# A change to a kernel

A Trainium2 kernel in raw Bass. Each change is traced through the code before it is run; then its result is given, and at the end why.

## The inputs

The reference program's inputs, by name, type and shape:

~~~text
L0_attn_a_x: float32 [2, 1024, 256]
L0_attn_a_Wq: float32 [256, 256]
L0_attn_a_Wk: float32 [256, 16]
L0_attn_a_Wv: float32 [256, 16]
L0_attn_a_Wo: float32 [256, 256]
L0_attn_a_bo: float32 [256]
L0_attn_b_wq: float32 [2048, 256]
L0_attn_b_wk: float32 [512, 256]
L0_attn_b_wv: float32 [512, 256]
L0_attn_b_wo: float32 [256, 2048]
L0_attn_b_q_norm_w: float32 [128]
L0_attn_b_k_norm_w: float32 [128]
L0_ffn_gate_W_packed: int32 [2048, 128]
L0_ffn_gate_scales: float32 [2048, 8]
L0_ffn_up_W_packed: int32 [2048, 128]
L0_ffn_up_scales: float32 [2048, 8]
L0_ffn_down_W_packed: int32 [256, 1024]
L0_ffn_down_scales: float32 [256, 64]
~~~

## The kernel

This version passes the check below. Parts that the changes do not touch are left out, as marked.

~~~python
import concourse.bass as bass
from concourse import mybir
from concourse.alu_op_type import AluOpType as ALU
from contextlib import ExitStack
F32 = mybir.dt.float32
F32R = mybir.dt.float32r
BF16 = mybir.dt.bfloat16
I32 = mybir.dt.int32
ACT = mybir.ActivationFunctionType
AX = mybir.AxisListType
P = 128
E = 256
B, T = 2, 1024
TILES = B * T // P
TB = T // P
CT = 4
CHUNKS = TILES // CT
C = CT * P
HA, DA = 16, 16
QKV = E + 2 * DA
QUADS = HA // 4
HB, KVB, DB = 16, 4, 128
# ... lines 23 to 25 left out
LN_EPS, RMS_EPS = 1e-5, 1e-6
RSQRT_SEED = float(0x5F3759DF)
POOL_CONST = 19
MAXES = [(i, h, 2) for i in range(CT) for h in (0, 2)] + [(i, h, 1) for i in range(CT, TB) for h in range(4)]
STEPS = CT + TB
# ... lines 31 to 36 stand in the diff
    def at(self, base):
        self.base, self.k = base, 0
    def link(self, ins):
        self.k += 1
        ins.then_inc(self.sem, 1)
        self.eng.wait_ge(self.sem, self.base + self.k)
def build(nc, x, Wq, Wk, Wv, Wo, bo, wq, wk, wv, wo, qw, kw, gW, gS, uW, uS, dW, dS, cos, sin, out, stop=9, dbg=None):
    ctx = ExitStack()
    with ctx:
        def sb(name, shape, dt, stack=ctx):
            return stack.enter_context(nc.sbuf_tensor(name, shape, dt))
        sems = {}
        def sem(name):
# ... lines 50 to 56 stand in the diff
        wul = sb("wul", [P, 2, MLP], F32R)
        ident = sb("ident", [P, P], F32)
        identb = sb("identb", [P, P], BF16)
        causal = sb("causal", [P, P], BF16)
        causalT = sb("causalT", [P, P], BF16)
        window = sb("window", [P, 3, E], BF16)
# ... lines 63 to 66 left out
        mean = sb("mean", [P, TILES], F32)
        rstd = sb("rstd", [P, TILES], F32)
# ... lines 69 to 73 left out
        mid = ExitStack()
# ... lines 75 to 81 left out
        mid = ExitStack()
# ... lines 83 to 87 left out
        mid = ExitStack()
# ... lines 89 to 113 left out
        mid = ExitStack()
# ... lines 115 to 122 left out
        mid = ExitStack()
        xT1 = sb("xT1", [P, 2, 2, P], F32, mid)
        qk = sb("qk", [P, 20, DB], F32, mid)
        rot = sb("rot", [P, 20, DB], F32, mid)
        qTb = sb("qTb", [P, HB, P], F32, mid)
        kTb = sb("kTb", [P, 2, KVB, P], F32, mid)
# ... lines 129 to 136 stand in the diff
        mid.close()
        s2.close()
        s.close()
        mid = ExitStack()
        tabs = sb("tabs", [P, 4, TB, DB], F32, mid)
        PT = sb("PT", [P, 2, C], F32, mid)
        vb = sb("vb", [P, 2, C], F32, mid)
        oT = sb("oT", [P, HB, P], F32, mid)
# ... lines 145 to 147 left out
        woT = wTb[:, 6144:10240].rearrange("p (h n) -> p h n", h=HB)
        ps = ctx.enter_context(nc.psum_tensor("ps", [P, 8, 512], F32))
        TP = [ps[:, 0, :], ps[:, 1, :]]
# ... lines 151 to 158 left out
        def w_psum(i, n):
            return TP[n % 2] if i < 2 else TP[n % 2].rearrange("p (a e) -> p a e", a=2)
        block = ctx.enter_context(nc.Block())
        @block.sync
        def _(sp):
            sp.dma_start(wqr[:, :, :], wq.rearrange("(h p) k -> p h k", p=P)).then_inc(sem("wq_in"), 16)
# ... lines 165 to 171 stand in the diff
            for i, (w, sc) in enumerate([(gW, gS), (uW, uS)]):
                sp.dma_start(raw[i][:, :].rearrange("p (t c) -> p t c", c=E),
                             w.rearrange("(t p r) c -> p t (r c)", p=P, r=2)).then_inc(sem(f"raw{i}_in"), 16)
                sp.dma_start(scl[i][:, :].rearrange("p (t c) -> p t c", c=16),
                             sc.rearrange("(t p r) c -> p t (r c)", p=P, r=2)).then_inc(sem(f"raw{i}_in"), 16)
            sp.dma_start(raw[2][:, :].rearrange("p (u c) -> p u c", u=2),
                         dW.rearrange("(u p) c -> p u c", u=2)).then_inc(sem("raw2_in"), 16)
            sp.dma_start(scl[2][:, :].rearrange("p (u c) -> p u c", u=2),
                         dS.rearrange("(u p) c -> p u c", u=2)).then_inc(sem("raw2_in"), 16)
            sp.wait_ge(sem("lo_ready"), 24)
            sp.dma_start(wd_keep[:, 0:NT * E], wdh[:, :, :].rearrange("p a b -> p (a b)").bitcast(F32)).then_inc(sem("wd_kept"), 16)
            sp.dma_start(wd_keep[:, NT * E:], wdl[:, :, :].rearrange("p a b -> p (a b)").bitcast(F32)).then_inc(sem("wd_kept"), 16)
            sp.dma_start(sa[:, :, 0:E], Wq.rearrange("(p r) n -> p r n", r=2)).then_inc(sem("wa_in"), 16)
            sp.dma_start(sa[:, :, E:E + DA], Wk.rearrange("(p r) n -> p r n", r=2)).then_inc(sem("wa_in"), 16)
            sp.dma_start(sa[:, :, E + DA:], Wv.rearrange("(p r) n -> p r n", r=2)).then_inc(sem("wa_in"), 16)
            sp.dma_start(so[:, :, :], Wo.rearrange("(p r) n -> p r n", r=2)).then_inc(sem("wa_in"), 16)
            sp.dma_start(bob[:, :], bo.rearrange("(a n) -> a n", a=1).broadcast_to([P, E])).then_inc(sem("wa_in"), 16)
            if stop >= 3:
                sp.wait_ge(sem("x_updated"), 16)
                sp.dma_start(wTb[:, :], wb_keep).then_inc(sem("wb_back"), 16)
                sp.wait_ge(sem("x_updated"), 16 + 2 * CHUNKS)
                for n in range(2):
                    sp.dma_start(tabs[:, n, :, 0:64], cos.rearrange("(t p) d -> p t d", p=P)).then_inc(sem("tab_in"), 16)
                    sp.dma_start(tabs[:, n, :, 64:128], sin.rearrange("(t p) d -> p t d", p=P)).then_inc(sem("tab_in"), 16)
# ... lines 196 to 209 stand in the diff
                sp.dma_start(out[b, a * C:(a + 1) * C, :].rearrange("(t p) e -> p t e", p=P),
                             X[:, c * CT:(c + 1) * CT, :]).then_inc(sem("out_written"), 16)
            sp.wait_ge(sem("out_written"), 16 * CHUNKS)
        @block.gpsimd
        def _(pool):
            def diagonal(m):
                pool.memset(m, 0.0).then_inc(sem("pool"), 1)
                pool.wait_ge(sem("pool"), diagonal.n + 1)
                pool.affine_select(out=m, in_=m, compare_op=ALU.not_equal, fill=1.0, base=0,
# ... lines 219 to 234 left out
            pool.memset(window[:, 1, P:E], BIG).then_inc(sem("pool"), 1)
# ... lines 236 to 239 left out
            if stop >= 1:
                pool.wait_ge(sem("wa_in"), 80)
                for b in range(B):
                    pool.wait_ge(sem("ln_ready"), 2 * (b + 1))
                    v = X[:, b * TB:(b + 1) * TB, :]
                    pool.tensor_tensor(v, v, bob[:, :].rearrange("p (a e) -> p a e", a=1).broadcast_to([P, TB, E]),
                                       ALU.add).then_inc(sem("bias_added"), 1)
            if stop >= 3:
                with pool.Fori(0, CHUNKS) as c:
                    for k in range(4 * CT):
                        pool.wait_ge(sem("rcb"), c * 4 * CT + k + 1)
                        v = prb[:, k % 2, :, :]
                        pool.tensor_tensor(v, v, rcb[:, k % 2, :].rearrange("p (h d) -> p h d", d=1).broadcast_to([P, 4, E]),
                                           ALU.mult).then_inc(sem("p_final"), 1)
        @block.scalar
        def _(act):
            def copy(o, i, s):
                act.activation(o, i, ACT.Copy).then_inc(sem(s), 1)
# ... lines 258 to 317 left out
            def ffn(f):
                n0 = CHUNKS + f * (CHUNKS + 1)
                split_chunk(n0, 0)
                with act.Fori(0, CHUNKS // 2) as i:
                    g = (i + f * 2) * 2 * NT
                    for st in range(2 * NT):
                        k, t = divmod(st, NT)
                        if st == NT + 2:
                            output(f, i, 0)
                        act.wait_ge(sem("gate_mm"), g + st + 1)
                        if st >= 2:
                            act.wait_ge(sem("prod"), g + st - 1)
                        act.activation(gel[:, st % 2, :], ps[:, 2 + st % 2, :], ACT.Gelu_apprx_tanh).then_inc(sem("gelu"), 1)
                        act.wait_ge(sem("prod"), g + st + 1)
                        if st >= 3:
                            act.wait_ge(sem("down_mm"), g + st - 2)
                        copy(inh[:, st % 3, :], prod[:, st % 2, :], "in_hi")
                        if t == FFN_SPLIT:
                            split_chunk(2 * i + (n0 + k + 1), 1 - k)
                    output(f, i, 1)
            def output(f, i, k):
                c = (i + f * 2) * 2 + k
                act.wait_ge(sem("down_mm"), (c + 1) * NT)
                act.wait_ge(sem("y_tp"), c * 2)
                copy(yT[:, :, :], ps[:, 6:8, :], "y_ready")
            if stop >= 2:
                ffn(0)
            if stop >= 3:
# ... lines 346 to 356 stand in the diff
                    h = 4 * (n - 1) if n else HB
# ... lines 358 to 410 stand in the diff
        def _(dve):
            ch = Chain(dve, sem("dve"))
            def rsqrt(y, v, t, out=None):
                ch.link(dve.tensor_scalar(t.bitcast(I32), v.bitcast(I32), 1, None, ALU.logical_shift_right))
                ch.link(dve.tensor_scalar(y.bitcast(I32), t.bitcast(I32), -1.0, RSQRT_SEED, ALU.mult, ALU.add))
                for n in range(3):
                    ch.link(dve.tensor_tensor(t, y, y, ALU.mult))
                    ch.link(dve.scalar_tensor_tensor(out=t, in0=t, scalar=-0.5, in1=v, op0=ALU.mult, op1=ALU.mult))
                    ch.link(dve.scalar_tensor_tensor(out=out if n == 2 and out is not None else y,
                                                     in0=t, scalar=1.5, in1=y, op0=ALU.add, op1=ALU.mult))
            LN_LINKS = 3 + RSQRT_LINKS
            def moments(c):
                dve.memset(ryy[:, :], 0.0)
                for t in range(CT):
                    last = dve.bn_stats(stats[:, t, :], X[:, c * CT + t, :])
                ch.link(last)
                dve.memset(rtmp[:, :], 0.0)
                for t in range(CT):
                    last = dve.bn_aggr(mv[:, t, :], stats[:, t, :])
                ch.link(last)
                dve.tensor_scalar(mean[:, bass.ds(c * CT, CT)], mv[:, :, 0], 1.0, None, ALU.mult)
                ch.link(dve.tensor_scalar(var[:, :], mv[:, :, 1], LN_EPS, None, ALU.add))
                rsqrt(ryy[:, :], var[:, :], rtmp[:, :], out=rstd[:, bass.ds(c * CT, CT)])
# ... lines 434 to 440 left out
            def split_x(n, hi, lo):
                for r in range(2):
                    dve.wait_ge(sem("xT_hi"), 2 * n + r + 1)
                    dve.tensor_tensor(lo[:, r, :], TP[r], hi[:, r, :].bitcast(F32), ALU.subtract).then_inc(sem("xT_lo"), 1)
            for i in range(3):
                dve.wait_ge(sem(f"raw{i}_in"), 32)
                for nib in range(2):
# ... lines 448 to 463 left out
                    dve.scalar_tensor_tensor(out=deq[nib][:, :], in0=val[:, :], scalar=-0.25, in1=sgn[:, :],
                                             op0=ALU.mult, op1=ALU.mult).then_inc(sem("deq"), 1)
# ... lines 466 to 471 left out
            base = ch.k
            assert base == 30
            if stop >= 1:
                dve.wait_ge(sem("x_in"), 16)
# ... lines 476 to 486 left out
                with dve.Fori(0, B) as b:
# ... lines 488 to 504 left out
                    dve.tensor_copy(vpad[:, :, 0:DA], qkv[:, :, E + DA:]).then_inc(sem("kv_pad"), 1)
                    with dve.Fori(0, QUADS) as qd:
# ... lines 507 to 510 left out
                        src = qkv[:, :, bass.ds(qd * 64, 64)].rearrange("p t (h d) -> p t h d", h=4)
# ... lines 512 to 517 left out
                        for n, (i, h0, nh) in enumerate(MAXES):
                            w = (i + 1) * P
                            dve.wait_ge(sem("s_mm"), u * len(MAXES) + n + 1)
                            bank = 2 + 2 * (n % 2)
# ... lines 522 to 532 left out
                        for cc in range(2):
# ... lines 534 to 537 left out
                            dve.tensor_tensor(
                                att[:, cc * CT:(cc + 1) * CT, bass.ds(qd * 64, 64)].rearrange("p t (h d) -> p t h d", h=4),
                                o[:, :, :, 0:DA], rec[:, :, :].rearrange("p t (h d) -> p t h d", d=1).broadcast_to([P, CT, 4, DA]),
                                ALU.mult).then_inc(sem("att"), 1)
                        assert ch.k == PER_Q, ch.k
                    for a in range(2):
                        for r in range(2):
                            dve.wait_ge(sem("att_hi"), b * 4 + a * 2 + r + 1)
                            dve.tensor_tensor(xTl1[:, r, :], TP[r], xTh1[:, r, :].bitcast(F32), ALU.subtract).then_inc(sem("att_lo"), 1)
                        if a == 0:
                            dve.wait_ge(sem("bias_added"), b + 1)
                        for t in range(CT):
                            xt = X[:, b * TB + a * CT + t, :]
                            dve.wait_ge(sem("oproj_mm"), b * TB + a * CT + t + 1)
                            dve.tensor_tensor(xt, xt, ps[:, 6 + t % 2, 0:E], ALU.add).then_inc(sem("x_updated"), 1)
                        dve.wait_ge(sem("x_updated"), b * TB + (a + 1) * CT)
# ... lines 554 to 556 left out
                dve.wait_ge(sem("x_updated"), TILES)
            def ffn(f, chain, updated, moments_too):
                n0 = CHUNKS + f * (CHUNKS + 1)
                def split_chunk(n, buf):
                    for r in range(2):
                        dve.wait_ge(sem("xT_hi"), 2 * n + r + 1)
                        dve.tensor_tensor(xTl2[:, buf, r, :], TP[r], xTh2[:, buf, r, :].bitcast(F32), ALU.subtract)\
                           .then_inc(sem("xT_lo"), 1)
                normalise(n0, 0)
                split_chunk(n0, 0)
                with dve.Fori(0, CHUNKS // 2) as i:
                    ch.at(chain + i * (2 * LN_LINKS))
                    g = (i + f * 2) * 2 * NT
                    def residual(k):
                        for m in range(2):
                            dve.wait_ge(sem("y_tp"), ((i + f * 2) * 2 + k) * 2 + m + 1)
                            xt = X[:, bass.ds(i * 2 * CT + (k * CT + 2 * m), 2), :]
                            dve.tensor_tensor(xt, xt, TP[m].rearrange("p (t e) -> p t e", t=2), ALU.add).then_inc(sem("x_updated"), 1)
                    for st in range(2 * NT):
                        k, t = divmod(st, NT)
                        dve.wait_ge(sem("gelu"), g + st + 1)
                        dve.wait_ge(sem("up_mm"), g + st + 1)
                        dve.tensor_tensor(prod[:, st % 2, :], gel[:, st % 2, :], ps[:, 4 + st % 2, :], ALU.mult)\
                           .then_inc(sem("prod"), 1)
                        dve.wait_ge(sem("in_hi"), g + st + 1)
                        dve.tensor_tensor(inl[:, st % 3, :], prod[:, st % 2, :], inh[:, st % 3, :].bitcast(F32), ALU.subtract)\
                           .then_inc(sem("in_lo"), 1)
                        if st == NT + 3:
                            residual(0)
                        if moments_too and st == NT + 4:
                            dve.wait_ge(sem("x_updated"), updated + i * 4 + 2)
                            moments(i * 2)
                        if t == FFN_NORM:
                            dve.wait_ge(sem("x_updated"), updated + i * 4 + 2 * k)
                            normalise(2 * i + (n0 + k + 1), (i * 2 + (k + 1)) % CHUNKS)
                        if t == FFN_SPLIT:
                            split_chunk(2 * i + (n0 + k + 1), 1 - k)
                    residual(1)
                    dve.wait_ge(sem("x_updated"), updated + i * 4 + 4)
                    if moments_too:
                        moments(i * 2 + 1)
# ... lines 598 to 600 left out
            if stop >= 3:
                dve.wait_ge(sem("tab_in"), 96)
                ch.at(base)
                cs = [tabs[:, n, :, 0:64] for n in range(2)]
                ws = [vb[:, 0, n * DB:(n + 1) * DB].rearrange("p (a d) -> p a d", a=1) for n in range(2)]
                for n in (1, 0):
                    w1, w2 = (ws[n][:, :, k * 64:(k + 1) * 64].broadcast_to([P, TB, 64]) for k in range(2))
                    co, si = tabs[:, 0, :, 0:64], tabs[:, 0, :, 64:128]
                    A, Bt = tabs[:, 2 * n, :, :], tabs[:, 2 * n + 1, :, :]
                    if n == 0:
                        co, si = tabs[:, 1, :, 0:64], tabs[:, 1, :, 64:128]
                    ch.link(dve.tensor_tensor(A[:, :, 0:64], co, w1, ALU.mult))
                    ch.link(dve.tensor_tensor(A[:, :, 64:128], co, w2, ALU.mult))
                    ch.link(dve.scalar_tensor_tensor(out=Bt[:, :, 0:64], in0=si, scalar=-1.0, in1=w2, op0=ALU.mult, op1=ALU.mult))
# ... lines 615 to 624 stand in the diff
                                      ALU.subtract, ALU.mult).then_inc(sem("xn1_ready"), 1)
                def squares(m, n):
                    dve.wait_ge(sem("proj_out"), m * 6 + n + 1)
# ... lines 628 to 670 stand in the diff
                        t = c * CT + u
                        m = c * CT + (u + 1)
# ... lines 673 to 721 stand in the diff
                return pe.transpose(o, i, ident[:, :])
            pe.wait_ge(sem("pool"), POOL_CONST)
            for n in range(20):
                if n == 0:
# ... lines 726 to 732 left out
                for k in range(4):
                    if n < 8:
                        r, h = n // 4, (n % 4) * 4 + k
                        src = wqr[:, h, r::2]
                    elif n < 12:
                        r, m = divmod(n - 8, 2)
                        src = wkvr[:, m, k, r::2]
                    else:
                        h, m = (n - 12) * 2 + k // 2, k % 2
                        src = wor[:, m, h, :]
                    last = tp(TP[n % 2][:, k * P:(k + 1) * P], src)
                last.then_inc(sem("wb_tp"), 1)
            for i in range(3):
                for nib in range(2):
                    pe.wait_ge(sem("deq"), i * 2 + nib + 1)
                    for k in range(4):
# ... lines 749 to 753 left out
                        for m in range(4):
                            if i < 2:
                                src = deq[nib][:, (4 * k + m) * P:(4 * k + m + 1) * P]
                            else:
                                t2, hh = 2 * k + m // 2, m % 2
                                src = deq[nib][:, hh * 1024 + t2 * P:hh * 1024 + (t2 + 1) * P]
# ... lines 760 to 771 left out
            if stop >= 1:
                pe.wait_ge(sem("wa_lo"), 2)
                with pe.Fori(0, B) as b:
                    for a in range(2):
# ... lines 776 to 781 left out
                        for t in range(CT):
                            if a == 0 and t < 2:
                                pe.wait_ge(sem("x_updated"), b * TB)
# ... lines 785 to 796 left out
                    with pe.Fori(0, QUADS) as qd:
# ... lines 798 to 808 left out
                        for n, (i, h0, nh) in enumerate(MAXES):
                            bank = 2 + 2 * (n % 2)
# ... lines 811 to 835 left out
                        def pv(step):
# ... lines 837 to 841 left out
                            for h in range(4):
                                last = pe.matmul(ps[32 * h:32 * h + 32, 6 + cc, w0:C], vpad[:, j, :],
                                                 prob[:, step % 2, h, 0:C - w0], start=j == 0, stop=j >= CT * cc,
                                                 skip_group_check=True)
# ... lines 846 to 851 left out
                        for step in range(STEPS):
                            cc, j = (0, step) if step < CT else (1, step - CT)
                            w0 = P * max(0, j - CT * cc)
                            for v in range(2):
# ... lines 856 to 858 left out
                                for h in range(2):
# ... lines 860 to 863 left out
                                    if diag:
                                        last = pe.matmul(bk[:, 0:P], identb[:, :], causalT[:, :], start=False, stop=True,
                                                         skip_group_check=True)
# ... lines 867 to 874 left out
                    for a in range(2):
# ... lines 876 to 882 left out
                        for t in range(CT):
                            n = a * CT + t
                            if n >= 2:
                                pe.wait_ge(sem("x_updated"), b * TB + n - 1)
# ... lines 887 to 891 left out
            def ffn(f, updated):
                n0 = CHUNKS + f * (CHUNKS + 1)
                transpose_x(n0, None, None)
                with pe.Fori(0, CHUNKS // 2) as i:
# ... lines 896 to 920 left out
                    for st in range(2 * NT + 2):
# ... lines 922 to 933 left out
                        if st < 2 * NT and t == FFN_TP:
                            pe.wait_ge(sem("x_updated"), updated + i * 4 + 2 * k)
                            transpose_x(2 * i + (n0 + 1 + k), None, None)
                    pe.wait_ge(sem("xT_lo"), (2 * i + (n0 + 3)) * 2)
                    output(1)
            if stop >= 2:
                pe.wait_ge(sem("x_updated"), TILES)
                ffn(0, TILES)
# ... lines 942 to 984 stand in the diff
                                          start=True, stop=False)
# ... lines 986 to 1034 stand in the diff
          "L0_ffn_down_W_packed", "L0_ffn_down_scales"]
def kernel(**inputs):
    import numpy as np
    import concourse.bacc as bacc
    from concourse.bass_utils import run_bass_kernel_spmd
# ... lines 1040 to 1054 left out
~~~

## The check

Each version is built for the chip and then run in the instruction-level simulator with its race detector on. The run must end, and the outputs must be finite and agree with the reference within bounds. A version can fail by a data race, a semaphore race, a deadlock, NaN or inf, wrong values, a read of memory that it has not written, or a refusal by the build. The simulator fills memory that was never written with NaN and refuses most reads of bytes that still belong to an earlier tile.

## Change 1, to the kernel above

~~~diff
--- before.py
+++ after.py
@@ -31,6 +31,9 @@
 EXPS = 2 * STEPS
 FFN_NORM, FFN_TP, FFN_SPLIT = 7, 9, 10
 RSQRT_LINKS = 2 + 3 * 3
+DONE_A = TILES
+DONE_F = DONE_A + 2 * CHUNKS
+DONE_B = DONE_F + TILES + 1
 class Chain:
     def __init__(self, eng, sem):
         self.eng, self.sem, self.base, self.k = eng, sem, 0, 0
@@ -50,7 +53,7 @@
             if name not in sems:
                 sems[name] = ctx.enter_context(nc.semaphore(name))
             return sems[name]
-        X = sb("X", [P, TILES, E], F32)
+        X = sb("X", [P, TILES + 1, E], F32)
         wgh = sb("wgh", [P, 2, MLP], F32R)
         wgl = sb("wgl", [P, 2, MLP], F32R)
         wuh = sb("wuh", [P, 2, MLP], F32R)
@@ -129,8 +132,10 @@
         prb = sb("prb", [P, 2, 4, E], F32, mid)
         sqb = sb("sqb", [P, 2, C], F32, mid)
         ssb = sb("ssb", [P, 20], F32, mid)
-        rqk = sb("rqk", [P, 20], F32, mid)
-        rqt = sb("rqt", [P, 20], F32, mid)
+        rq = sb("rq", [P, 2, HB], F32, mid)
+        rk = sb("rk", [P, KVB], F32, mid)
+        rqt = sb("rqt", [P, HB], F32, mid)
+        nmx = sb("nmx", [P, 4], F32, mid)
         nmb = sb("nmb", [P, 2, 4], F32, mid)
         rsb = sb("rsb", [P, 2, 4], F32, mid)
         rcb = sb("rcb", [P, 2, 4], F32, mid)
@@ -165,7 +170,7 @@
             sp.dma_start(wkvr[:, 0, :, :], wk.rearrange("(h p) k -> p h k", p=P)).then_inc(sem("wkv_in"), 16)
             sp.dma_start(wkvr[:, 1, :, :], wv.rearrange("(h p) k -> p h k", p=P)).then_inc(sem("wkv_in"), 16)
             sp.dma_start(wor[:, :, :, :], wo.rearrange("(u p) (h d) -> p u h d", p=P, d=P)).then_inc(sem("wo_in"), 16)
-            sp.dma_start(X[:, :, :], x.rearrange("b (t p) e -> p (b t) e", p=P)).then_inc(sem("x_in"), 16)
+            sp.dma_start(X[:, 0:TILES, :], x.rearrange("b (t p) e -> p (b t) e", p=P)).then_inc(sem("x_in"), 16)
             sp.wait_ge(sem("wb_ready"), 20)
             sp.dma_start(wb_keep, wTs[:, :]).then_inc(sem("wb_kept"), 16)
             sp.wait_ge(sem("wb_kept"), 16)
@@ -196,14 +201,14 @@
                 sp.dma_start(vb[:, 0, 0:DB], qw.rearrange("(a n) -> a n", a=1).broadcast_to([P, DB])).then_inc(sem("tab_in"), 16)
                 sp.dma_start(vb[:, 0, DB:2 * DB], kw.rearrange("(a n) -> a n", a=1).broadcast_to([P, DB])).then_inc(sem("tab_in"), 16)
             if stop >= 4:
-                sp.wait_ge(sem("x_updated"), 16 + 2 * CHUNKS + TILES)
+                sp.wait_ge(sem("x_updated"), DONE_B)
                 sp.wait_ge(sem("wd_kept"), 32)
-                sp.wait_ge(sem("proj_out"), 6 * (TILES + 1))
+                sp.wait_ge(sem("proj_out"), 5 + 6 * TILES)
                 sp.dma_start(wdh[:, :, :].rearrange("p a b -> p (a b)").bitcast(F32), wd_keep[:, 0:NT * E]).then_inc(sem("wd_back"), 16)
                 sp.dma_start(wdl[:, :, :].rearrange("p a b -> p (a b)").bitcast(F32), wd_keep[:, NT * E:]).then_inc(sem("wd_back"), 16)
-            done = {0: 0, 1: 16, 2: 16 + 2 * CHUNKS, 3: 16 + 2 * CHUNKS + TILES}.get(stop)
+            done = {0: 0, 1: 16, 2: 16 + 2 * CHUNKS, 3: DONE_B}.get(stop)
             for c in range(CHUNKS):
-                sp.wait_ge(sem("x_updated"), done if done is not None else 16 + 2 * CHUNKS + TILES + 2 * (c + 1))
+                sp.wait_ge(sem("x_updated"), done if done is not None else DONE_B + 2 * (c + 1))
                 if stop == 0:
                     sp.wait_ge(sem("x_in"), 16)
                 b, a = divmod(c, CHUNKS // B)
@@ -346,11 +351,11 @@
                 def tokens(m):
                     act.wait_ge(sem("xn1_tp"), m + 1)
                     copy(xT1[:, TPAR, :, :], TP[0][:, 0:E].rearrange("p (r k) -> p r k", r=2), "xT1")
-                def projected(m, n):
-                    act.wait_ge(sem("proj_mm"), m * 6 + n + 1)
-                    src = ps[:, 2 + n % 2, :]
+                def projected(j, m, n, bank):
+                    act.wait_ge(sem("proj_mm"), j + 1)
+                    src = ps[:, 2 + bank, :]
                     if n == 5:
-                        copy(vb[:, MPAR, :], src, "proj_out")
+                        copy(vb[:, VPAR, :], src, "proj_out")
                         return
                     if n == 0:
                         act.wait_ge(sem("qk_tp"), m * 5)
@@ -358,53 +363,66 @@
                     act.activation(qk[:, h:h + 4, :], src.rearrange("p (h d) -> p h d", h=4), ACT.Copy)
                     act.wait_ge(sem("ss"), m * 5 + max(0, n - 1))
                     act.activation(sqb[:, n % 2, :], src, ACT.Square).then_inc(sem("proj_out"), 1)
-                def transposed(m):
-                    for n in range(5):
-                        act.wait_ge(sem("qk_tp"), m * 5 + n + 1)
-                        dst = kTb[:, MPAR, :, :] if n == 0 else qTb[:, 4 * (n - 1):4 * n, :]
-                        copy(dst, TP[n % 2].rearrange("p (h q) -> p h q", h=4), "qkT")
+                def transposed(m, n):
+                    act.wait_ge(sem("qk_tp"), m * 5 + n + 1)
+                    dst = kTb[:, MPAR, :, :] if n == 0 else qTb[:, 4 * (n - 1):4 * n, :]
+                    copy(dst, TP[n % 2].rearrange("p (h q) -> p h q", h=4), "qkT")
+                def prob_half(k):
+                    act.wait_ge(sem("p_tp"), k * 2 + 1)
+                    act.wait_ge(sem("pvb"), k)
+                    copy(PT[:, 0, :], TP[0], "PT0")
+                def group_out(k, g):
+                    act.wait_ge(sem("pvb"), k + 1)
+                    copy(oT[:, 4 * g:4 * g + 4, :], ps[:, 6, :].rearrange("p (h q) -> p h q", h=4), "oT")
                 TPAR, MPAR = 0, 0
                 tokens(0)
-                for n in range(6):
-                    projected(0, n)
+                for n in range(5):
+                    projected(n, 0, n, n % 2)
                 TPAR = 1
                 tokens(1)
-                transposed(0)
+                for n in range(5):
+                    transposed(0, n)
                 with act.Fori(0, CHUNKS) as c:
                     for u in range(CT):
                         t = c * CT + u
                         m = c * CT + (u + 1)
-                        TPAR, MPAR = u % 2, (u + 1) % 2
+                        TPAR, MPAR, VPAR = u % 2, (u + 1) % 2, u % 2
                         def exps(g):
                             act.wait_ge(sem("nmb"), t * 4 + g + 1)
-                            act.wait_ge(sem("p_tp"), 2 * (t * 4 + max(0, g - 1)))
+                            act.wait_ge(sem("p_tp"), 2 * (t * 4 + g))
                             for h in range(4):
                                 act.activation(prb[:, g % 2, h, :], ps[:, 4 + h // 2, (h % 2) * E:(h % 2 + 1) * E],
-                                               ACT.Exp, bias=nmb[:, g % 2, h:h + 1],
+                                               ACT.Exp, bias=nmb[:, g % 2, h:h + 1], scale=rq[:, u % 2, 4 * g + h:4 * g + h + 1],
                                                accum_out=rsb[:, g % 2, h:h + 1]).then_inc(sem("expb"), 1)
-                        def half(g):
-                            act.wait_ge(sem("p_tp"), 2 * (t * 4 + g) + 1)
-                            act.wait_ge(sem("pvb"), t * 4 + g)
-                            copy(PT[:, 0, :], TP[0], "PT0")
-                            act.wait_ge(sem("pvb"), t * 4 + g + 1)
-                            if g == 0:
-                                act.wait_ge(sem("wo_mm"), t)
-                            copy(oT[:, 4 * g:4 * g + 4, :], ps[:, 6, :].rearrange("p (h q) -> p h q", h=4), "oT")
+                        def project(j, n):
+                            projected(t * 6 + (5 + j), m, n, (j + 1) % 2)
+                        def finish(g):
+                            group_out(t * 4 + g, (g - 1) % 4)
                         exps(0)
-                        projected(m, 0)
-                        projected(m, 1)
+                        prob_half(t * 4)
+                        finish(0)
+                        project(0, 5)
+                        project(1, 0)
+                        project(2, 1)
                         exps(1)
-                        half(0)
+                        prob_half(t * 4 + 1)
+                        project(3, 2)
+                        finish(1)
+                        project(4, 3)
+                        project(5, 4)
+                        exps(2)
+                        prob_half(t * 4 + 2)
+                        tokens(c * CT + (u + 2))
+                        finish(2)
+                        exps(3)
+                        prob_half(t * 4 + 3)
+                        transposed(m, 0)
+                        transposed(m, 1)
+                        finish(3)
                         for n in (2, 3, 4):
-                            projected(m, n)
-                        exps(2)
-                        half(1)
-                        exps(3)
-                        half(2)
-                        tokens(c * CT + (u + 2))
-                        half(3)
-                        projected(m, 5)
-                        transposed(m)
+                            transposed(m, n)
+                prob_half(4 * TILES)
+                group_out(4 * TILES, 3)
             if stop >= 4:
                 ffn(1)
         @block.vector
@@ -615,10 +633,13 @@
                     ch.link(dve.tensor_tensor(Bt[:, :, 64:128], si, w1, ALU.mult))
                 dve.memset(kTb[:, 1, :, :], 0.0)
                 ch.link(dve.memset(vb[:, 1, :], 0.0))
-                dve.memset(rqt[:, :], 0.0).then_inc(sem("tables"), 1)
+                dve.memset(X[:, TILES, :], 0.0)
+                dve.memset(oT[:, :, :], 0.0)
+                dve.memset(prb[:, 1, :, :], 0.0).then_inc(sem("tables"), 1)
                 base += 9
-                PER_M = 2 + RSQRT_LINKS + 3
-                PER_C = CT * PER_M + LN_LINKS
+                PER_K = 2 + 1 + RSQRT_LINKS
+                PER_M = PER_K + 2 * 2 + 1 + RSQRT_LINKS
+                PER_C = CT * (PER_M + 1 + 4) + LN_LINKS
                 def token_tile(m, x, par):
                     dve.wait_ge(sem("xn1_tp"), m - 1 if not isinstance(m, int) else max(0, m - 1))
                     dve.tensor_scalar(xn[:, par, :], X[:, x, :], mean[:, bass.ds(x, 1)], rstd[:, bass.ds(x, 1)],
@@ -628,43 +649,49 @@
                     dve.tensor_reduce(ssb[:, 16:20] if n == 0 else ssb[:, 4 * n - 4:4 * n],
                                       sqb[:, n % 2, :].rearrange("p (h d) -> p h d", h=4), AX.X, ALU.add)\
                        .then_inc(sem("ss"), 1)
-                def norms(m):
-                    dve.wait_ge(sem("ss"), m * 5 + 5)
-                    ch.link(dve.tensor_scalar(ssb[:, :], ssb[:, :], 1.0 / DB, RMS_EPS, ALU.mult, ALU.add))
-                    rsqrt(rqk[:, :], ssb[:, :], rqt[:, :])
-                    ch.link(dve.tensor_scalar(rqk[:, 0:HB], rqk[:, 0:HB], float(DB) ** -0.5, None, ALU.mult))
                 def table(n, x, h, lo, hi):
                     return tabs[:, n, x, lo:hi].rearrange("p (a d) -> p a d", a=1).broadcast_to([P, h, hi - lo])
-                def rope_swapped(x):
-                    for n, h0, h1 in ((0, 0, HB), (2, HB, 20)):
-                        q = qk[:, h0:h1, :]
-                        dve.tensor_tensor(rot[:, h0:h1, 0:64], q[:, :, 64:128], table(n + 1, x, h1 - h0, 0, 64), ALU.mult)
-                        last = dve.tensor_tensor(rot[:, h0:h1, 64:128], q[:, :, 0:64], table(n + 1, x, h1 - h0, 64, 128), ALU.mult)
-                    ch.link(last)
-                def rope_straight(x):
-                    for n, h0, h1 in ((0, 0, HB), (2, HB, 20)):
-                        q = qk[:, h0:h1, :]
-                        last = dve.tensor_tensor(q, q, table(n, x, h1 - h0, 0, DB), ALU.mult)
-                    ch.link(last)
-                def rope_sum():
-                    ch.link(dve.tensor_tensor(qk[:, :, :], qk[:, :, :], rot[:, :, :], ALU.add))
-                def scale():
-                    for h0, h1 in ((HB, 20), (0, HB)):
-                        q = qk[:, h0:h1, :]
-                        r = rqk[:, h0:h1].rearrange("p (h d) -> p h d", d=1).broadcast_to([P, h1 - h0, DB])
-                        dve.tensor_tensor(q, q, r, ALU.mult).then_inc(sem("qk_final"), 1)
+                def rope(x, h0, h1, n):
+                    q, o, h = qk[:, h0:h1, :], rot[:, h0:h1, :], h1 - h0
+                    dve.tensor_tensor(o[:, :, 0:64], q[:, :, 64:128], table(n + 1, x, h, 0, 64), ALU.mult)
+                    ch.link(dve.tensor_tensor(o[:, :, 64:128], q[:, :, 0:64], table(n + 1, x, h, 64, 128), ALU.mult))
+                    ch.link(dve.tensor_tensor(q, q, table(n, x, h, 0, DB), ALU.mult))
+                    return dve.tensor_tensor(q, q, o, ALU.add)
+                def rope_k(x):
+                    ch.link(rope(x, HB, 20, 2))
+                def rope_q(x, half):
+                    rope(x, 8 * half, 8 * half + 8, 0).then_inc(sem("qk_final"), 1)
+                def norm_k(m):
+                    dve.wait_ge(sem("ss"), m * 5 + 1)
+                    ch.link(dve.tensor_scalar(ssb[:, HB:20], ssb[:, HB:20], 1.0 / DB, RMS_EPS, ALU.mult, ALU.add))
+                    rsqrt(rk[:, :], ssb[:, HB:20], rqt[:, 0:KVB])
+                    q = qk[:, HB:20, :]
+                    r = rk[:, :].rearrange("p (h d) -> p h d", d=1).broadcast_to([P, KVB, DB])
+                    dve.tensor_tensor(q, q, r, ALU.mult).then_inc(sem("qk_final"), 1)
+                def norm_q(m, par):
+                    dve.wait_ge(sem("ss"), m * 5 + 5)
+                    ch.link(dve.tensor_scalar(ssb[:, 0:HB], ssb[:, 0:HB], RMS_EPS * DB, None, ALU.add))
+                    rsqrt(rq[:, par, :], ssb[:, 0:HB], rqt[:, :])
+                def prob_half(k):
+                    dve.wait_ge(sem("p_tp"), k * 2 + 2)
+                    dve.wait_ge(sem("pvb"), k)
+                    dve.tensor_copy(PT[:, 1, :], TP[1]).then_inc(sem("PT1"), 1)
+                def residual(t, x):
+                    dve.wait_ge(sem("wo_mm"), t * 4 + 2)
+                    xt = X[:, x, :]
+                    dve.tensor_tensor(xt, xt, ps[:, 7, 0:E], ALU.add).then_inc(sem("x_updated"), 1)
                 ch.at(base)
                 token_tile(0, 0, 0)
                 token_tile(1, 1, 1)
                 for n in range(5):
                     squares(0, n)
-                norms(0)
-                rope_swapped(0)
-                rope_straight(0)
-                rope_sum()
-                scale()
-                assert ch.k == PER_M
-                base += PER_M
+                rope_k(0)
+                norm_k(0)
+                rope_q(0, 0)
+                rope_q(0, 1)
+                norm_q(0, 0)
+                assert ch.k == PER_M + 1, ch.k
+                base += ch.k
                 with dve.Fori(0, CHUNKS) as c:
                     ch.at(base + c * PER_C)
                     for u in range(CT):
@@ -673,49 +700,52 @@
                         x = m % TB
                         def maxima(g):
                             dve.wait_ge(sem("sb_mm"), t * 4 + g + 1)
+                            ch.link(dve.tensor_reduce(nmx[:, :], ps[:, 4:6, :].rearrange("p a (h k) -> p (a h) k", h=2),
+                                                      AX.X, ALU.max, negate=True))
                             dve.wait_ge(sem("expb"), 4 * (t * 4 + max(0, g - 1)))
-                            dve.tensor_reduce(nmb[:, g % 2, :], ps[:, 4:6, :].rearrange("p a (h k) -> p (a h) k", h=2),
-                                              AX.X, ALU.max, negate=True).then_inc(sem("nmb"), 1)
+                            dve.tensor_tensor(nmb[:, g % 2, :], nmx[:, :], rq[:, u % 2, 4 * g:4 * g + 4], ALU.mult)\
+                               .then_inc(sem("nmb"), 1)
                         def sums(g):
                             dve.wait_ge(sem("expb"), 4 * (t * 4 + g + 1))
                             dve.wait_ge(sem("p_final"), t * 4 + max(0, g - 1))
                             dve.reciprocal(rcb[:, g % 2, :], rsb[:, g % 2, :]).then_inc(sem("rcb"), 1)
-                        def half(g):
-                            dve.wait_ge(sem("p_tp"), 2 * (t * 4 + g) + 2)
-                            dve.wait_ge(sem("pvb"), t * 4 + g)
-                            dve.tensor_copy(PT[:, 1, :], TP[1]).then_inc(sem("PT1"), 1)
                         maxima(0)
+                        prob_half(t * 4)
+                        sums(0)
+                        token_tile(c * CT + (u + 2), (c * CT + (u + 2)) % TILES, u % 2)
                         squares(m, 0)
+                        rope_k(x)
+                        maxima(1)
+                        prob_half(t * 4 + 1)
                         squares(m, 1)
-                        sums(0)
-                        maxima(1)
-                        half(0)
                         sums(1)
-                        for n in (2, 3, 4):
-                            squares(m, n)
+                        residual(t, (t + TILES) % (TILES + 1))
+                        norm_k(m)
+                        squares(m, 2)
+                        rope_q(x, 0)
                         maxima(2)
-                        norms(m)
-                        rope_swapped(x)
+                        squares(m, 3)
+                        prob_half(t * 4 + 2)
                         sums(2)
-                        half(1)
+                        squares(m, 4)
+                        if u == 0:
+                            dve.wait_ge(sem("x_updated"), c * CT + (DONE_F + 1))
+                            moments((c + (CHUNKS - 1)) % CHUNKS)
+                        rope_q(x, 1)
                         maxima(3)
-                        rope_straight(x)
+                        prob_half(t * 4 + 3)
                         sums(3)
-                        rope_sum()
-                        half(2)
-                        token_tile(c * CT + (u + 2), (c * CT + (u + 2)) % TILES, u % 2)
-                        scale()
-                        half(3)
-                        dve.wait_ge(sem("wo_mm"), t + 1)
-                        xt = X[:, t, :]
-                        dve.tensor_tensor(xt, xt, ps[:, 7, 0:E], ALU.add).then_inc(sem("x_updated"), 1)
-                    dve.wait_ge(sem("x_updated"), c * CT + (TILES + 2 * CHUNKS + CT))
-                    moments(c)
+                        norm_q(m, (u + 1) % 2)
                     assert ch.k == PER_C, (ch.k, PER_C)
                 base += CHUNKS * PER_C
-                dve.wait_ge(sem("x_updated"), TILES + 2 * CHUNKS + TILES)
+                prob_half(4 * TILES)
+                residual(TILES, TILES - 1)
+                dve.wait_ge(sem("x_updated"), DONE_B)
+                ch.at(base)
+                moments(CHUNKS - 1)
+                base += LN_LINKS
             if stop >= 4:
-                ffn(1, base, TILES + 2 * CHUNKS + TILES, False)
+                ffn(1, base, DONE_B, False)
         @block.tensor
         def _(pe):
             def tp(o, i, parts=P):
@@ -942,43 +972,65 @@
             if stop >= 3:
                 pe.wait_ge(sem("tables"), 1)
                 pe.wait_ge(sem("wb_back"), 16)
-                done = TILES + 2 * CHUNKS
                 def tokens(m, par):
                     pe.wait_ge(sem("xn1_ready"), m + 1)
                     for r in range(2):
                         last = tp(TP[0][:, r * P:(r + 1) * P], xn[:, par, r::2])
                     last.then_inc(sem("xn1_tp"), 1)
-                def project(m, n, par):
-                    if n == 0:
-                        pe.wait_ge(sem("xT1"), m + 1)
-                    pe.wait_ge(sem("proj_out"), m * 6 + max(0, n - 1))
+                def project(j, n, par, bank):
+                    pe.wait_ge(sem("proj_out"), j - 1 if not isinstance(j, int) else max(0, j - 1))
                     w = wkvT[:, :, 0:C] if n == 0 else wkvT[:, :, C:2 * C] if n == 5 else wqT[:, :, (n - 1) * C:n * C]
                     for r in range(2):
-                        last = pe.matmul(ps[:, 2 + n % 2, :], xT1[:, par, r, :], w[:, r, :], start=r == 0, stop=r == 1)
+                        last = pe.matmul(ps[:, 2 + bank, :], xT1[:, par, r, :], w[:, r, :], start=r == 0, stop=r == 1)
                     last.then_inc(sem("proj_mm"), 1)
-                def transpose_qk(m):
-                    for n in range(5):
-                        pe.wait_ge(sem("qk_final"), m * 2 + (1 if n == 0 else 2))
-                        if n >= 2:
-                            pe.wait_ge(sem("qkT"), m * 5 + n - 1)
-                        for k in range(4):
-                            h = HB + k if n == 0 else 4 * (n - 1) + k
-                            last = tp(TP[n % 2][:, k * P:(k + 1) * P], qk[:, h, :])
-                        last.then_inc(sem("qk_tp"), 1)
-                pe.wait_ge(sem("x_updated"), done)
+                def transpose_qk(m, n):
+                    pe.wait_ge(sem("qk_final"), m * 3 + (1, 2, 2, 3, 3)[n])
+                    if n >= 2:
+                        pe.wait_ge(sem("qkT"), m * 5 + n - 1)
+                    for k in range(4):
+                        h = HB + k if n == 0 else 4 * (n - 1) + k
+                        last = tp(TP[n % 2][:, k * P:(k + 1) * P], qk[:, h, :])
+                    last.then_inc(sem("qk_tp"), 1)
+                def transpose_p(k, g, bank_read):
+                    pe.wait_ge(sem("p_final"), k)
+                    for kt in range(2):
+                        s, v = bank_read[kt]
+                        pe.wait_ge(sem(s), v)
+                        for h in range(4):
+                            last = tp(TP[kt][:, h * P:(h + 1) * P], prb[:, g % 2, h, kt * P:(kt + 1) * P])
+                        last.then_inc(sem("p_tp"), 1)
+                def values(k, g):
+                    pe.wait_ge(sem("oT"), k)
+                    for kt in range(2):
+                        pe.wait_ge(sem("PT0" if kt == 0 else "PT1"), k + 1)
+                        last = pe.matmul(ps[:, 6, :], vb[:, kt, g * DB:(g + 1) * DB], PT[:, kt, :], start=kt == 0, stop=kt == 1)
+                    last.then_inc(sem("pvb"), 1)
+                def wo_part(k, g, read=None):
+                    pe.wait_ge(sem("oT"), k)
+                    if g == 0:
+                        pe.wait_ge(sem("x_updated"), read)
+                    for h in range(4 * g, 4 * g + 4):
+                        last = pe.matmul(ps[:, 7, 0:E], oT[:, h, :], woT[:, h, :], start=h == 0, stop=h == HB - 1,
+                                         skip_group_check=True)
+                    last.then_inc(sem("wo_mm"), 1)
+                pe.wait_ge(sem("x_updated"), DONE_F)
                 tokens(0, 0)
-                for n in range(6):
-                    project(0, n, 0)
+                pe.wait_ge(sem("xT1"), 1)
+                for n in range(5):
+                    project(n, n, 0, n % 2)
                 tokens(1, 1)
                 pe.wait_ge(sem("xT1"), 2)
-                transpose_qk(0)
+                for n in range(5):
+                    transpose_qk(0, n)
                 with pe.Fori(0, CHUNKS) as c:
                     for u in range(CT):
                         t = c * CT + u
                         m = c * CT + (u + 1)
+                        k = t * 4
+                        nx = (u + 1) % 2
                         def scores(g):
                             pe.wait_ge(sem("qkT"), t * 5 + g + 2)
-                            pe.wait_ge(sem("expb"), 4 * (t * 4 + g))
+                            pe.wait_ge(sem("expb"), 4 * (k + g))
                             for h in range(4):
                                 o = ps[:, 4 + h // 2, (h % 2) * E:(h % 2 + 1) * E]
                                 pe.matmul(o.rearrange("p (a k) -> p a k", a=2), qTb[:, 4 * g + h, :], kTb[:, :, g, :],
@@ -986,49 +1038,49 @@
                                 w = window[:, 2, :] if u % 2 else window[:, 0, :] if u else window[:, 1 - c % 2, :]
                                 last = pe.matmul(o, identb[:, :], w, start=False, stop=True)
                             last.then_inc(sem("sb_mm"), 1)
-                        def values(g):
-                            pe.wait_ge(sem("p_final"), t * 4 + g + 1)
-                            for kt in range(2):
-                                if g == 0:
-                                    pe.wait_ge(sem("qkT"), t * 5 + 5)
-                                else:
-                                    pe.wait_ge(sem("PT0" if kt == 0 else "PT1"), t * 4 + g)
-                                if g == 3 and kt == 0:
-                                    pe.wait_ge(sem("xT1"), c * CT + (u + 3))
-                                for h in range(4):
-                                    last = tp(TP[kt][:, h * P:(h + 1) * P], prb[:, g % 2, h, kt * P:(kt + 1) * P])
-                                last.then_inc(sem("p_tp"), 1)
-                            pe.wait_ge(sem("oT"), t * 4 + g)
-                            for kt in range(2):
-                                pe.wait_ge(sem("PT0" if kt == 0 else "PT1"), t * 4 + g + 1)
-                                last = pe.matmul(ps[:, 6, :], vb[:, kt, g * DB:(g + 1) * DB], PT[:, kt, :], start=kt == 0, stop=kt == 1)
-                            last.then_inc(sem("pvb"), 1)
-                        nx = (u + 1) % 2
+                        def unit(j, n, par):
+                            project(t * 6 + (5 + j), n, par, (j + 1) % 2)
                         scores(0)
-                        project(m, 0, nx)
-                        project(m, 1, nx)
+                        transpose_p(k, 3, [("qkT", t * 5 + 5)] * 2)
+                        wo_part(k, 2)
+                        unit(0, 5, u % 2)
+                        values(k, 3)
+                        pe.wait_ge(sem("xT1"), c * CT + (u + 2))
+                        unit(1, 0, nx)
+                        unit(2, 1, nx)
                         scores(1)
-                        values(0)
+                        transpose_p(k + 1, 0, [("PT0", k + 1), ("PT1", k + 1)])
+                        wo_part(k + 1, 3)
+                        unit(3, 2, nx)
+                        values(k + 1, 0)
+                        unit(4, 3, nx)
+                        unit(5, 4, nx)
+                        scores(2)
+                        transpose_p(k + 2, 1, [("PT0", k + 2), ("PT1", k + 2)])
+                        wo_part(k + 2, 0, t + (DONE_F + 1))
+                        pe.wait_ge(sem("PT0"), k + 3)
+                        tokens(c * CT + (u + 2), u % 2)
+                        values(k + 2, 1)
+                        scores(3)
+                        transpose_p(k + 3, 2, [("xT1", c * CT + (u + 3)), ("PT1", k + 3)])
+                        wo_part(k + 3, 1)
+                        pe.wait_ge(sem("PT0"), k + 4)
+                        transpose_qk(m, 0)
+                        pe.wait_ge(sem("PT1"), k + 4)
+                        transpose_qk(m, 1)
+                        values(k + 3, 2)
                         for n in (2, 3, 4):
-                            project(m, n, nx)
-                        scores(2)
-                        values(1)
-                        project(m, 5, nx)
-                        scores(3)
-                        values(2)
-                        tokens(c * CT + (u + 2), u % 2)
-                        values(3)
-                        pe.wait_ge(sem("oT"), t * 4 + 4)
-                        pe.wait_ge(sem("x_updated"), done + t)
-                        for h in range(HB):
-                            last = pe.matmul(ps[:, 7, 0:E], oT[:, h, :], woT[:, h, :], start=h == 0, stop=h == HB - 1)
-                        last.then_inc(sem("wo_mm"), 1)
-                        transpose_qk(m)
+                            transpose_qk(m, n)
+                k = 4 * TILES
+                transpose_p(k, 3, [("qkT", TILES * 5 + 5)] * 2)
+                wo_part(k, 2)
+                values(k, 3)
+                wo_part(k + 1, 3)
             if stop >= 4:
                 pe.wait_ge(sem("wd_back"), 32)
-                pe.wait_ge(sem("x_updated"), done + TILES)
+                pe.wait_ge(sem("x_updated"), DONE_B)
                 pe.wait_ge(sem("qkT"), (TILES + 1) * 5)
-                ffn(1, done + TILES)
+                ffn(1, DONE_B)
 _ORDER = ["L0_attn_a_x", "L0_attn_a_Wq", "L0_attn_a_Wk", "L0_attn_a_Wv", "L0_attn_a_Wo", "L0_attn_a_bo",
           "L0_attn_b_wq", "L0_attn_b_wk", "L0_attn_b_wv", "L0_attn_b_wo", "L0_attn_b_q_norm_w", "L0_attn_b_k_norm_w",
           "L0_ffn_gate_W_packed", "L0_ffn_gate_scales", "L0_ffn_up_W_packed", "L0_ffn_up_scales",
~~~

### Trace

1. Hunks in order.
- Constants: `DONE_A`=16, `DONE_F`=24, `DONE_B`=41.
- `X` gains tile 16; `rqk` is replaced by `rq`, `rk`, `nmx`; the `x` load fills tiles 0..15.
- SP waits become `x_updated`≥41 and `proj_out`≥101.
- ACT: `projected` takes index and bank; new `prob_half`, `group_out`; exps gain `scale=rq`; new order, lagging one group; epilogue.
- DVE: memsets of `X[:,16]`, `oT`, `prb[:,1]`; rope and norms split into k and q; `residual` lags a tile; `moments` moves; `nmx` step.
- PE: `project`, `transpose_qk`, `transpose_p`, `values`, `wo_part` (bank 7 in four parts); new order; epilogue.

2. Counts.
- `proj_out`: 5+6·16=101, matching SP.
- `x_updated`: 24+16+1=41.
- Chain: `PER_K`=2+1+11=14. `PER_M`=14+4+1+11=30. Counted links: `rope_k` 3, `norm_k` 12, `rope_q` 2×2, `norm_q` 12, total 31=`PER_M+1`. A tile adds 4 from `maxima`: 4·35+14=154=`PER_C`. Both asserts hold.
- `qk_final` rises 3 per m: k, q0, q1, fitting (1,2,2,3,3).

3. Can tile t=0 (k=0, m=1) deadlock?
- PE `transpose_p(0)` needs `qkT`≥5, given by ACT's prologue; `p_tp`=2.
- ACT `exps(0)` needs `nmb`≥1, which comes from `maxima(0)` after `scores(0)`.
- `prob_half(0)` on both engines gives `PT0`=`PT1`=1; `values(0,3)` gives `pvb`=1; `finish(0)` gives `oT`=1.
- ACT `project(1,0)` needs `proj_mm`≥7. `unit(1)` follows `values` and waits `proj_out`≥5, already met.
- ACT `project(2,1)` has `ss`≥5, already met. Index 8 (n=2) needs `ss`≥6, from `squares(1,0)`, early on DVE. Index 9 needs `ss`≥7, from `squares(1,1)` after DVE `prob_half(1)`, available. Index 10 needs `ss`≥8, from `squares(1,2)` after `residual(0)`, whose `wo_mm`≥2 comes from `wo_part(1,3)`, before `unit(3)`.
- `transpose_p(1)` needs `p_final`≥1: `sums(0)` after `expb`≥4.
- `wo_part(2,0)` needs `x_updated`≥25, given by `residual(0)`.
- `transposed(1,0..1)` precede `finish(3)`; PE issues `values(3,2)` after `transpose_qk(1,1)`, which needs `qk_final`≥5.
- Epilogue: `residual(16,15)` needs `wo_mm`≥66; 64+2 are issued. Pool gives `p_final`=64. No cycle appears.

4. Is `proj_out` indexed consistently? Per tile the ACT order is n=5,0,1,2,3,4 at indices 6t+5…6t+10. `squares(m,n)` waits 6m+n+1=6t+7+n; n=0 sits at index 6t+6, count 6t+7. The banks alternate with index parity, and `j-1` frees the bank used at j−2.

5. `prb` overwrite. Does `exps(g)` destroy probabilities still being transposed? It writes slot g%2, last holding global group K−2 (K=4t+g), transposed by call K−1. That needs `p_tp`≥2K, which is the new wait. Pool's multiply precedes that call through `p_final`≥K−1. `transpose_p(0,3)` reads `prb[:,1]`, memset with the `tables` increment that PE waits on; `exps(1)` waits `p_tp`≥2.

6. Memsets without their own increment. `X[:,16]` is read by DVE `residual(0)` after many chain waits on later DVE instructions. `oT` is read by PE `wo_part(0,2)` after `tables`, incremented by a DVE instruction queued behind the memset. The Trainium skill (PSUM page) calls the VectorE queue strict FIFO, which is issue order; its VectorE page says a following op does not start until the pipe empties, and warns this is not a visibility fence. Here one instruction intervenes and its completion semaphore is waited on. Whether the detector credits that, the Trainium skill does not say; it stays a residual risk.

7. Do the new memsets alias live memory? `oT` lies in the scope of `tabs` and `vb`, and `prb` in an earlier scope; both overlay FFN buffers. The memsets follow `tab_in`≥96, whose DMAs were issued after `x_updated`≥24, the last FFN residual. FFN0's final trip also runs `normalise`/`split_chunk` for n0+4, ended on DVE before `residual(1)`. The FFN allocations are left out.

8. `rq`. `norm_q(m)` writes slot (u+1)%2 at tile end. The readers of that slot were DVE's `maxima` and ACT's exps of tile t−1, long covered by `sums`. ACT reads slot u%2 after `nmb`, incremented after the linked rsqrt. Arithmetic: rsqrt(ss+εD)=D^-½·rsqrt(ss/D+ε), so norm and scale are both kept. `bias`=−max·rq with rq>0. The mask is scaled by rq too; `BIG` is left out.

9. `ssb`, `nmx`, `qk`, `rot`.
- `norm_k` waits `ss`≥5m+1 before rewriting `ssb[16:20]`; `norm_q` waits 5m+5.
- `nmx`: the reduce in `maxima(g+1)` overwrites what the unlinked `tensor_tensor` of `maxima(g)` read. `sums(g)` waits `expb`≥4(K+1), which follows `nmb`≥K+1, so the read is complete.
- `rope_q(x,0)` reads heads 0..7, written at n=1,2; `squares(m,2)` precedes it. `rope_q(x,1)` follows `squares(m,4)`. In `rope`, the first multiply is covered by the link on the second.
- ACT's rewrite of `qk` at n=0 waits `qk_tp`≥5m. The unlinked final adds are covered by `qk_final` through those transposes.
- `rot` is DVE-only, with links in between.

10. TP banks.
- `transpose_qk(m,0)` writes TP0 after `PT0`≥k+4; (m,1) writes TP1 after `PT1`≥k+4.
- `tokens` writes TP0 after `PT0`≥k+3; `transpose_p(k+3)` waits `xT1`≥t+3.
- In the prologue `tokens(1,1)` follows `xT1`≥1.
- `PT` rewrite waits `pvb`≥k, and bank 6 rewrite waits `oT`≥k.

11. `qTb`, `kTb`, `xT1`, `xn`.
- `transposed(m,0..1)` follow `exps(3)` in ACT order, and `qk_tp` increments come after `scores(3)` on PE; the Trainium skill (TensorE page) states that matmuls complete in program order.
- `xT1` slot u%2 is rewritten after `xn1_tp`≥t+3, later on PE than `unit(0,5,u%2)`.
- `token_tile(t+2)` waits `xn1_tp`≥t+1 for the slot read by `tokens(t)`.

12. `vb`. At tile t, `project(0,5)` writes slot t%2, which held V(t−2), still needed by `values(k,3)` for tile t−1. ACT runs `finish(0)` first, waiting `pvb`≥k+1, so the order holds. At t=0, `values(0,3)` reads slot 0 columns 384..511 and multiplies them by zeros; that slot has only `qw`, `kw` in columns 0..255 (`vb[:, 0, 0:DB]`, `vb[:, 0, DB:2 * DB]`).

13. Following that read. `values(0,3)` with kt=0 takes `vb[:, 0, 3*128:4*128]` as stationary operand. Writers of `vb[:,0,256:512]` before it: the DMAs stop at 256; the memset covers `vb[:, 1, :]` only. The old prologue ran `for n in range(6)`, with `projected(0,5)` filling `vb[:, 0, :]`; the new one runs `range(5)`. The first full write is `project(0,5)` of tile 0, ordered after `finish(0)`, hence after the read. So the bytes were never written under the name `vb`. They overlay a freed scope (`s.close()`), so they most likely hold earlier tensors' data, which the simulator refuses. Were they NaN-filled instead, never having been written, the read would be refused as well; the product itself goes to `oT` heads 12..15, bank 7 and `X[:,16]`, never an output, since the `start=h == 0` matmul overwrites bank 7's columns and `group_out(4,3)` rewrites those heads.

14. Remaining places. `wo_part(0,2)` and `(1,3)` accumulate in bank 7 without a start, feeding only the dummy tile. `wo_part(k+2,0)` reads the group copied at `oT`≥k+2: group 0 at count k+2, consistent. `moments((c+3)%4)` at c=0 recomputes chunk 3 unchanged; at c≥1 it waits for residual of tile 4c−1. Tokens wrapped to tiles 0, 1 are dummies.

15. Weighing. Counts, order and banks close. The read of `vb[:,0,384:512]` in `values(0,3)` happens on every schedule, in the first tile, before any write. It ranks above the memset ordering of step 6 and the unstarted bank-7 accumulation, which comes slightly earlier in PE order. The forecast is a refused read of unwritten or stale bytes, with NaN on the way as second possibility.

Verdict before the run: it reads memory that it has not written, or goes out of bounds (chance of passing: 12 in 100).

### Result

The version read memory that it had not written, or went out of bounds.

~~~text
RuntimeError: Attempt to read data for sbuf tensor vb (id: 86) accessed memory that's potentially conflicting with
  - wdl (line 50, 
~~~

## Trying a fix

Steps 12 and 13 found it: `vb`, id 86, is the tensor read, and `wdl` is the first conflicting name before the message is cut. `values(k, 3)` at k=0 needs bytes written under the name `vb` in `vb[:, 0, 384:512]`, as slot 1 already has.

~~~diff
--- before.py
+++ after.py
@@ -634,4 +634,5 @@
                 dve.memset(kTb[:, 1, :, :], 0.0)
                 ch.link(dve.memset(vb[:, 1, :], 0.0))
+                dve.memset(vb[:, 0, 3 * DB:C], 0.0)
                 dve.memset(X[:, TILES, :], 0.0)
                 dve.memset(oT[:, :, :], 0.0)
~~~

The memset writes exactly the columns of the first value product, ahead of the `tables` increment that TensorE awaits. It misses `qw` and `kw` in columns 0 to 255 and adds no chain link, so counts stay. Open risks are ordering against old users of the `wdl` bytes, though the memset of slot 1 is a passing neighbour, the unlinked memsets, bank 7 accumulating without a start, and the mask now scaled by `rq`. A pass is more likely than not. Chance of passing: 71 in 100.

The patched version passed the check.

The pass confirms that defined bytes in slot 0, columns 384 to 511, remove the refused read. The patch only quiets the check: by the code the product of those bytes reaches no output with or without the memset, so the outputs are the same. The memset adds no wait, and the lagged schedule stays whole. The run does not show that the mask scaled by `rq` suits other inputs, and the patched version was not run on a chip.

## Why change 1 failed

The rule comes from the check: most reads of bytes that still belong to an earlier tensor are refused, this matmul operand's too, even where the product is thrown away. Before the change, the `n == 5` trip of the prologue filled slot 0 of `vb` before any value product, beside the memset of slot 1.

By the code only the checker objects (not run on a chip): the product goes to `oT` heads 12..15, bank 7 and dummy tile `X[:, 16]`. The `start=h == 0` matmul overwrites bank 7's columns, per the Trainium skill's "PSUM — Partial Sum Buffer", and `group_out(4, 3)` rewrites those heads.

The trace in hindsight. Steps 12 and 13 decided it, and they hold. The message, cut after its first name, settles step 13's doubt between NaN fill and stale data: the simulator still counts bytes of the read as `wdl`'s. That overlay was a guess from left-out allocations, as was step 7's "both overlay FFN buffers"; step 8 left the size of the unprinted `BIG` open. The patched version keeps the unlinked memsets of step 6 and the unstarted bank-7 accumulation of step 14, so the simulator accepts both; neither was run on a chip.

To carry over. When a loop is skewed so that its first trip runs a dummy pass for tile −1, list every operand that pass reads, slot and columns, and find who wrote those bytes under that tensor's name. Check this against any write that the change moved from the prologue into the loop.
